# A change to a kernel

A Trainium2 kernel in raw Bass. Each change is traced through the code before it is run; then its result is given, and at the end why.

## The kernel

This version passes the check below. Parts that the changes do not touch are left out, as marked.

~~~python
from contextlib import ExitStack
import concourse.bass as bass
from concourse import mybir
F32 = mybir.dt.float32
BF16 = mybir.dt.bfloat16
ALU = mybir.AluOpType
ACT = mybir.ActivationFunctionType
X = mybir.AxisListType.X
RADD = bass.bass_isa.ReduceOp.add
RMAX = bass.bass_isa.ReduceOp.max
P = 128
B = 2
D = 128
C = 96
N = 512
T = N // P
# ... lines 17 to 23 left out
        self.engine, self.semaphore = engine, semaphore
# ... lines 25 to 38 left out
def wide(ap, n):
    return ap.unsqueeze(2).broadcast_to([ap.shape[0], ap.shape[1], n])
def build(nc, i, out):
    with ExitStack() as ctx:
        def sb(name, shape, dt=F32):
            return ctx.enter_context(nc.sbuf_tensor(name, shape, dt))
        def sem(name):
            return ctx.enter_context(nc.semaphore(name))
        PS = ctx.enter_context(nc.psum_tensor("PS", [P, 8, 512], F32))
        def bank(b):
            return PS[:, b, :]
        def quarters(b):
            return PS[:, b, :].rearrange("p (t d) -> p t d", t=4)
        x = sb("x", [P, T, D])
        xn = sb("xn", [P, T, D])
        xT = sb("xT", [P, N])
        ident = sb("ident", [P, P])
        identb = sb("identb", [P, P], BF16)
# ... lines 57 to 72 left out
        def place(at, shape):
            return place_in(room, at, shape)
        def place_weights(at, shape):
# ... lines 76 to 81 stand in the diff
        act_chain = sem("act_chain")
        pool_chain = sem("pool_chain")
        x_updated = sem("x_updated")
# ... lines 85 to 208 left out
        def act_copy(dst, src):
            return nc.scalar.activation(dst, src, ACT.Copy)
# ... lines 211 to 338 left out
        equal = sb("equal", [P, T, 16])
        first = sb("first", [P, T, 16])
        second = sb("second", [P, T, 16])
        chosen = sb("chosen", [P, T, 16])
        comb = sb("comb", [P, T, 16])
        most = sb("most", [P, T])
# ... lines 345 to 357 stand in the diff
                link(nc.vector.tensor_reduce(most[:], v[:, :, 0:E], X, ALU.max))
                link(nc.vector.tensor_tensor(equal[:, :, 0:E], v[:, :, 0:E], wide(most[:], E), ALU.is_equal))
# ... lines 360 to 373 left out
        def weights_dve(link, E, eps_of_all=0.0, eps=0.0):
# ... lines 375 to 385 left out
        we = place_weights(5888, [P, E1, D])
        weT = place_weights(6912, [P, E1, D])
        wg1 = sb("wg1", [P, E1])
# ... lines 389 to 398 stand in the diff
        l1_bias = sem("l1_bias")
        l1_y = sem("l1_y")
# ... lines 401 to 407 stand in the diff
                ins.then_inc(l1_we_turned, 1)
        def l1_prepare_act(act):
            for half in range(2):
                act.wait_ge(l1_we_turned, half + 1)
                act_copy(weT[:, 4 * half:4 * half + 4, :], quarters(half)).then_inc(l1_weT, 1)
        def l1_pe(pe):
# ... lines 414 to 420 stand in the diff
                nc.tensor.matmul(bank(g), xT[:, t * P:(t + 1) * P], weT[:, 4 * half:4 * half + 4, :],
# ... lines 422 to 430 left out
            for g in (6, 7):
                pe.wait_ge(l1_used, 1)
# ... lines 433 to 441 stand in the diff
            dve.wait_ge(gate_exp, 1)
# ... lines 443 to 465 left out
        wq2 = sb("wq2", [P, D])
        wk2 = sb("wk2", [C, D])
        wv2 = sb("wv2", [C, D])
        bq2 = sb("bq2", [P, 1])
        bk2 = sb("bk2", [P, 1])
        bv2 = sb("bv2", [P, D])
        queryT = sb("queryT", [P, N])
        keyT = place(4096, [P, M])
# ... lines 474 to 480 stand in the diff
# ... lines 481 to 487 left out
# ... lines 488 to 494 stand in the diff
                                 start=True, stop=True).then_inc(l2_kv_ps, 1)
            for half in range(2):
                for q in range(4):
                    k = 4 * half + q
                    ins = nc.tensor.matmul(bank(4 + half)[:, q * P:(q + 1) * P], ctxT[:, k * P:(k + 1) * P], wv2[:],
# ... lines 500 to 512 stand in the diff
                                        bv2[:].unsqueeze(1).broadcast_to([P, 4, D]), ALU.add).then_inc(l2_value, 1)
# ... lines 514 to 573 left out
        w1 = room2[:, 0:4096].rearrange("p (e c d) -> p e c d", e=E3, c=4)
        w1T = room2[:, 4096:8192].rearrange("p (e h) -> p e h", e=E3)
        wg3 = sb("wg3", [E3, D])
        wg3T = sb("wg3T", [P, E3])
        wo3 = sb("wo3", [P, H3])
        wo3T = sb("wo3T", [P, 2, D])
        bo3 = sb("bo3", [P, D])
        b1 = sb("b1", [E3, 2 * H3])
# ... lines 582 to 586 left out
        sig = place(4096, [P, T, H3])
# ... lines 588 to 599 stand in the diff
        l3_mixed = sem("l3_mixed")
        l3_turned = sem("l3_turned")
# ... lines 602 to 608 stand in the diff
            link(nc.vector.tensor_tensor(b1[:], b1[:], b1_mid[:], ALU.subtract))
# ... lines 610 to 616 stand in the diff
                ins = nc.tensor.transpose(bank(4)[:, (k + 1) * P:(k + 2) * P], wo3[:, k * P:(k + 1) * P], ident[:])
# ... lines 618 to 624 left out
        def l3_prepare_act(act):
# ... lines 626 to 628 left out
            for e in range(E3):
                act.wait_ge(l3_w_turned, e + 2)
                act_copy(w1T[:, e, :], bank(e % 4)).then_inc(l3_w, 1)
        def l3_pe(pe):
            pe.wait_ge(ln_xT, 4)
# ... lines 634 to 640 stand in the diff
                    pe.wait_ge(l3_used, T * e + (t + 1))
                    nc.tensor.matmul(bank(t), xT[:, t * P:(t + 1) * P], w1T[:, bass.ds(e, 1), :], start=True, stop=False)
                    nc.tensor.matmul(bank(t), ones3[:], b1_rows[:, bass.ds(e, 1), :], start=False, stop=True).then_inc(l3_hidden, 1)
# ... lines 644 to 654 left out
        def l3_act(act):
# ... lines 656 to 659 left out
            for k in range(2):
                act.wait_ge(l3_turned, k + 1)
                act_copy(mixedT[:, k, :], bank(4 + k)).then_inc(l3_mixedT, 1)
        def l3_dve(dve, link):
# ... lines 664 to 670 stand in the diff
# ... lines 671 to 722 left out
        ones = sb("ones", [P, P])
# ... lines 724 to 736 left out
        cat = sb("cat", [P, N + B])
# ... lines 738 to 744 stand in the diff
# ... lines 745 to 754 left out
        def l4_const_pool():
            for j, size in ((D2V, D * C), (IMG, D * D), (TXT, D * D), (ATT0, 64 * D), (ATT1, 64 * D), (FF1, F4 * 2 * D), (FF2, D * F4)):
# ... lines 757 to 767 stand in the diff
            nc.vector.tensor_reduce(abs_sum[0:64, ATT0:ATT1 + 1], wa4[:], X, ALU.add, apply_absolute_value=True).then_inc(l4_sums, 1)
# ... lines 769 to 817 left out
        def ints_dve(link, n, src, size, rows=P):
# ... lines 819 to 953 left out
        E5 = 16
        K5 = N // B
        S5 = float(D) ** -0.5
        proj5 = place_weights(0, [P, E5, 3 * D])
        oproj5 = place_weights(6144, [P, E5, D])
        sim5 = sb("sim5", [P, E5])
        squares5 = sb("squares5", [P, E5])
        norm5 = sb("norm5", [P, E5])
        gates5 = sb("gates5", [P, E5])
        xnorm5 = sb("xnorm5", [P, T])
        idle5 = sb("idle5", [P, T])
        parts5 = sb("parts5", [P, T, 3 * E5], BF16)
        comb5T = sb("comb5T", [P, N], BF16)
        pick5 = sb("pick5", [P, E5, P], BF16)
        scaled = place(4096, [P, 2, N])
        qkv5 = place(5120, [P, T, 3 * D])
        key5T = place(6656, [P, N])
# ... lines 971 to 978 stand in the diff
        l5_norm = sem("l5_norm")
        l5_gate = sem("l5_gate")
# ... lines 981 to 990 stand in the diff
# ... lines 991 to 996 left out
        def l5_const_pool(pool, link):
            link(nc.gpsimd.memset(pick5[:], 0.0))
# ... lines 999 to 1007 stand in the diff
            dve.wait_ge(l5_gate, 1)
            link(nc.vector.tensor_scalar(gates5[:], gates5[:], 1.0, None, ALU.add))
            link(nc.vector.reciprocal(gates5[:], gates5[:]))
            dve.wait_ge(l5_norm, 1)
            nc.vector.tensor_tensor(sim5[:], sim5[:], norm5[:], ALU.mult).then_inc(l5_sim, 1)
        def l5_sim_pe(pe):
            pe.wait_ge(l5_squares, 1)
# ... lines 1015 to 1021 stand in the diff
# ... lines 1022 to 1025 left out
        def l5_router_dve(dve, link):
            dve.wait_ge(ln_rows, 6 * T)
# ... lines 1028 to 1034 stand in the diff
            top2_dve(link, logits, E5)
# ... lines 1036 to 1044 left out
            for k in range(3):
                part = parts5[:, :, k * E5:(k + 1) * E5]
# ... lines 1047 to 1067 stand in the diff
                             start=True, stop=True).then_inc(l5_weight[phase], 1)
# ... lines 1069 to 1086 left out
        def l5_sum_dve(dve, phase, source):
            dve.sem_inc(l5_scaled[phase], 2)
            with dve.Fori(0, E5 // 2) as pair:
                for k in range(2):
                    dve.wait_ge(l5_weight[phase], 2 * pair + (k + 1))
# ... lines 1092 to 1098 stand in the diff
            pe.wait_ge(l5_qkv, 4)
# ... lines 1100 to 1148 left out
        J6 = D // H6
# ... lines 1150 to 1152 left out
        wq6 = sb("wq6", [P, D])
        wkv6 = sb("wkv6", [P, 2, C])
        wo6 = sb("wo6", [P, D])
        bq6 = sb("bq6", [P, 1])
        bk6 = sb("bk6", [P, 1])
        bkv6 = sb("bkv6", [P, 2 * D])
        bo6 = sb("bo6", [P, D])
# ... lines 1160 to 1177 left out
        o6_stack = room2[:, 0:512]
# ... lines 1179 to 1185 stand in the diff
        l6_k_ps = sem("l6_k_ps")
# ... lines 1187 to 1207 left out
        l6_o_stack = sem("l6_o_stack")
# ... lines 1209 to 1215 stand in the diff
            for k in range(2):
# ... lines 1217 to 1227 left out
        def l6_prepare_act(act):
            act.wait_ge(l6_w_turned, 1)
            b0 = bank(0)
            act_copy(wq6T[:].rearrange("p (j h) -> p j h", j=J6), b0[:, 0:P].rearrange("p (h j) -> p j h", j=J6)).then_inc(l6_w, 1)
            act_copy(wo6T[:], b0[:, P:2 * P]).then_inc(l6_w, 1)
            kv = b0[0:C, 2 * P:4 * P].rearrange("p (h s j) -> p s j h", s=2, j=J6)
# ... lines 1234 to 1240 stand in the diff
                act_copy(value6[:, 4 * half:4 * half + 4, :, :],
                         bank(3 + half).rearrange("p (k h j) -> p k h j", k=4, j=J6)).then_inc(l6_v_raw, 1)
        def split_parts(engine, link, parts, whole, done):
            for a in range(3):
                ins = engine.tensor_copy(parts[:, a, :], whole)
                if a < 2:
                    link(ins)
# ... lines 1248 to 1254 stand in the diff
            split_parts(nc.gpsimd, link, k6_parts, key6, l6_k_parts)
            pool.wait_ge(l6_v_raw, 2)
            bv = bkv6[:].rearrange("p (h s j) -> p s h j", s=2, j=J6)[:, 1]
            for k in range(MT):
                nc.gpsimd.tensor_tensor(value6[:, k, :, :], value6[:, k, :, :], bv, ALU.add).then_inc(l6_value, 1)
# ... lines 1260 to 1266 stand in the diff
                for b in range(3):
                    r = (3 * a + b) * J6
                    sp.dma_start(key6_stack[r:r + J6, :, :], k6_parts[:, b, :]).then_inc(l6_k_stack, 16)
# ... lines 1270 to 1284 left out
        def at(g):
            return g if isinstance(g, int) else bass.ds(g, 1)
# ... lines 1287 to 1316 left out
        def l6_head_pe(pe, g, first=False, turn=True, rows=True):
# ... lines 1318 to 1360 left out
        def l6_rows_dve(dve, g, first=False):
# ... lines 1362 to 1404 left out
        def l6_pool(pool):
# ... lines 1406 to 1409 left out
            with pool.Fori(1, H6) as g:
                for b in range(2):
                    half = slice(b * KT6, (b + 1) * KT6)
                    pool.wait_ge(l6_o_ps, 2 * g - (1 - b))
                    nc.gpsimd.tensor_copy(value_head[:, half, 0:J6], value6[:, half, bass.ds(g, 1), :].rearrange("p k a j -> p k (a j)")).then_inc(l6_value_head, 1)
# ... lines 1415 to 1420 stand in the diff
        w27 = [place_weights(1536 * s + 1024, [P, 4, D]) for s in range(2)]
# ... lines 1422 to 1445 stand in the diff
            sp.dma_start(w27[slot], w2).then_inc(l7_loaded[slot], 16)
        def l7_loads_sp(sp):
# ... lines 1448 to 1549 stand in the diff
        def row(v, n):
            return v.unsqueeze(0).broadcast_to([n, v.shape[0]])
        block = ctx.enter_context(nc.Block())
        @block.sync
        def _(sp):
# ... lines 1555 to 1558 left out
# ... lines 1559 to 1579 stand in the diff
# ... lines 1580 to 1594 left out
            for k, part in enumerate((b1_hi, b1_mid, b1_lo)):
# ... lines 1596 to 1614 stand in the diff
            sp.wait_ge(x_updated, T * 8)
# ... lines 1616 to 1618 left out
        def _(pool):
# ... lines 1620 to 1627 left out
            for n in range(1, 8):
# ... lines 1629 to 1631 left out
                if n == 5:
                    l5_xnorm_pool(pool)
# ... lines 1634 to 1639 stand in the diff
# ... lines 1640 to 1736 left out
~~~

## The check

Each version is built for the chip and then run in the instruction-level simulator with its race detector on. The run must end, and the outputs must be finite and agree with the reference within bounds. A version can fail by a data race, a semaphore race, a deadlock, NaN or inf, wrong values, a read of memory that it has not written, or a refusal by the build. The simulator fills memory that was never written with NaN and refuses most reads of bytes that still belong to an earlier tile.

## Change 1, to the kernel above

~~~diff
--- before.py
+++ after.py
@@ -76,6 +76,8 @@
             return place_in(weight_room, at, shape)
         x_loaded = sem("x_loaded")
         ctx_loaded = sem("ctx_loaded")
+        early_loaded = sem("early_loaded")
+        late_loaded = sem("late_loaded")
         ident_zero = sem("ident_zero")
         ident_done = sem("ident_done")
         dve_chain = sem("dve_chain")
@@ -345,13 +347,17 @@
         peak = sb("peak", [P, T])
         total = sb("total", [P, T])
         total2 = sb("total2", [P, T])
-        rev_done = sem("rev_done")
+        constants = sem("constants")
+        router_logits = sem("router_logits")
+        comb_parts = sem("comb_parts")
+        comb_parts_ps = sem("comb_parts_ps")
+        comb_rows = sem("comb_rows")
         gate_shifted = sem("gate_shifted")
         gate_exp = sem("gate_exp")
         def rev_pool():
             for e in range(16):
                 ins = nc.gpsimd.memset(rev[:, :, e], 16.0 - e)
-            ins.then_inc(rev_done, 1)
+            ins.then_inc(constants, 1)
         def top2_dve(link, values, E):
             v = values
             for pick in (first, second):
@@ -389,10 +395,8 @@
         bg1 = sb("bg1", [P, E1])
         be1 = sb("be1", [E1, D])
         combT = sb("combT", [16, N])
-        l1_loaded = sem("l1_loaded")
         l1_we_turned = sem("l1_we_turned")
         l1_weT = sem("l1_weT")
-        l1_logits = sem("l1_logits")
         l1_comb = sem("l1_comb")
         l1_combT_ps = sem("l1_combT_ps")
         l1_combT = sem("l1_combT")
@@ -401,7 +405,7 @@
         l1_used = sem("l1_used")
         l1_added = sem("l1_added")
         def l1_prepare_pe(pe):
-            pe.wait_ge(l1_loaded, 16 * 4)
+            pe.wait_ge(early_loaded, 16 * 15)
             for half in range(2):
                 for q in range(4):
                     ins = nc.tensor.transpose(bank(half)[:, q * P:(q + 1) * P], we[:, 4 * half + q, :], ident[:])
@@ -414,7 +418,7 @@
             pe.wait_ge(ln_xT, 2)
             for t in range(T):
                 ins = nc.tensor.matmul(bank(6)[:, t * E1:(t + 1) * E1], xT[:, t * P:(t + 1) * P], wg1[:], start=True, stop=True)
-            ins.then_inc(l1_logits, 1)
+            ins.then_inc(router_logits, 1)
             pe.wait_ge(l1_weT, 2)
             for g in range(6):
                 half, t = g // T, g % T
@@ -433,9 +437,9 @@
                 nc.tensor.matmul(bank(g - 6), xT[:, (g % T) * P:(g % T + 1) * P], weT[:, 4:8, :],
                                  start=True, stop=True).then_inc(l1_y, 1)
         def l1_dve(dve, link):
-            dve.wait_ge(l1_loaded, 16 * 4)
-            dve.wait_ge(rev_done, 1)
-            dve.wait_ge(l1_logits, 1)
+            dve.wait_ge(early_loaded, 16 * 15)
+            dve.wait_ge(constants, 1)
+            dve.wait_ge(router_logits, 1)
             link(nc.vector.tensor_tensor(logits[:, :, 0:E1], bank(6)[:, 0:T * E1].rearrange("p (t e) -> p t e", t=T),
                                          bg1[:].unsqueeze(1).broadcast_to([P, T, E1]), ALU.add))
             shift_dve(link, logits, E1)
@@ -474,7 +478,6 @@
         value = place(5120, [P, MT, D])
         att = place(0, [P, T, KB])
         attT = place(2048, [P, T, KB]).rearrange("p t (k q) -> p t k q", q=P)
-        l2_loaded = sem("l2_loaded")
         l2_kv_ps = sem("l2_kv_ps")
         l2_keyT = sem("l2_keyT")
         l2_value = sem("l2_value")
@@ -488,7 +491,7 @@
         att_copied = sem("att_copied")
         att_out = sem("att_out")
         def l2_prepare_pe(pe):
-            pe.wait_ge(l2_loaded, 16 * 6)
+            pe.wait_ge(early_loaded, 16 * 15)
             pe.wait_ge(x_updated, 2 * T)
             for half in range(2):
                 nc.tensor.matmul(bank(2 + half), wk2[:], ctxT[:, half * 512:(half + 1) * 512],
@@ -500,13 +503,13 @@
                                            start=True, stop=True)
                 ins.then_inc(l2_kv_ps, 1)
         def l2_prepare_act(act):
-            act.wait_ge(l2_loaded, 16 * 6)
+            act.wait_ge(early_loaded, 16 * 15)
             for half in range(2):
                 act.wait_ge(l2_kv_ps, half + 1)
                 nc.scalar.activation(keyT[:, half * 512:(half + 1) * 512], bank(2 + half), ACT.Identity,
                                      bias=bk2[:]).then_inc(l2_keyT, 1)
         def l2_prepare_dve(dve):
-            dve.wait_ge(l2_loaded, 16 * 6)
+            dve.wait_ge(early_loaded, 16 * 15)
             for half in range(2):
                 dve.wait_ge(l2_kv_ps, half + 3)
                 nc.vector.tensor_tensor(value[:, 4 * half:4 * half + 4, :], quarters(4 + half),
@@ -588,12 +591,10 @@
         gated = place(5120, [P, T, H3])
         mixed = place(6144, [P, T, H3])
         mixedT = place(7168, [P, 2, N])
-        l3_loaded = sem("l3_loaded")
         l3_b1_parts = sem("l3_b1_parts")
         l3_b1_rows = sem("l3_b1_rows")
         l3_w_turned = sem("l3_w_turned")
         l3_w = sem("l3_w")
-        l3_logits = sem("l3_logits")
         l3_hidden = sem("l3_hidden")
         l3_sig = sem("l3_sig")
         l3_used = sem("l3_used")
@@ -602,7 +603,7 @@
         l3_mixedT = sem("l3_mixedT")
         l3_out = sem("l3_out")
         def l3_parts_dve(dve, link):
-            dve.wait_ge(l3_loaded, 16 * 5)
+            dve.wait_ge(early_loaded, 16 * 15)
             link(nc.vector.tensor_copy(b1_hi[:], b1[:]))
             link(nc.vector.tensor_tensor(b1[:], b1[:], b1_hi[:], ALU.subtract))
             link(nc.vector.tensor_copy(b1_mid[:], b1[:]))
@@ -610,7 +611,7 @@
             nc.vector.memset(ones3[:], 1.0)
             nc.vector.tensor_copy(b1_lo[:], b1[:]).then_inc(l3_b1_parts, 1)
         def l3_prepare_pe(pe):
-            pe.wait_ge(l3_loaded, 16 * 5)
+            pe.wait_ge(early_loaded, 16 * 15)
             pe.wait_ge(x_updated, 3 * T)
             nc.tensor.transpose(bank(4)[:, 0:E3], wg3[:], ident[0:E3, 0:E3])
             for k in range(2):
@@ -634,7 +635,7 @@
             pe.wait_ge(l3_w, 2 + E3)
             for t in range(T):
                 ins = nc.tensor.matmul(bank(6)[:, t * E3:(t + 1) * E3], xT[:, t * P:(t + 1) * P], wg3T[:], start=True, stop=True)
-            ins.then_inc(l3_logits, 1)
+            ins.then_inc(router_logits, 1)
             pe.wait_ge(l3_b1_rows, 16 * 3)
             with pe.Fori(0, E3) as e:
                 for t in range(T):
@@ -664,7 +665,7 @@
             dve.sem_inc(l3_used, T)
             for t in range(T):
                 nc.vector.memset(mixed[:, t, :], 0.0).then_inc(l3_mixed, 1)
-            dve.wait_ge(l3_logits, 1)
+            dve.wait_ge(router_logits, 2)
             link(nc.vector.tensor_copy(logits[:, :, 0:E3], bank(6)[:, 0:T * E3].rearrange("p (t e) -> p t e", t=T)))
             shift_dve(link, logits, E3)
             dve.wait_ge(gate_exp, 2)
@@ -738,7 +739,6 @@
         hid4 = place(6144, [P, 4, N])
         l4_loaded = sem("l4_loaded")
         l4_ba = sem("l4_ba")
-        l4_const = sem("l4_const")
         l4_sums = sem("l4_sums")
         l4_sums_ps = sem("l4_sums_ps")
         l4_ternary = sem("l4_ternary")
@@ -757,11 +757,11 @@
                 nc.gpsimd.memset(one_over[:, j:j + 1], 1.0 / size)
             nc.gpsimd.memset(abs_sum[:], 0.0)
             nc.gpsimd.memset(part_max[:], 0.0)
-            nc.gpsimd.memset(ones[:], 1.0).then_inc(l4_const, 1)
+            nc.gpsimd.memset(ones[:], 1.0).then_inc(constants, 1)
         WEIGHTS4 = ((wd4, td4, D2V, P), (wi4, ti4, IMG, P), (wt4, tt4, TXT, P), (wf14, tf14, FF1, P), (wf24, tf24, FF2, P))
         def l4_ternary_dve(dve, link):
             dve.wait_ge(l4_loaded, 16 * 17)
-            dve.wait_ge(l4_const, 1)
+            dve.wait_ge(constants, 2)
             for w, _, j, rows in WEIGHTS4:
                 axis = mybir.AxisListType.XY if w is wf14 else X
                 nc.vector.tensor_reduce(abs_sum[:, j:j + 1], w[:], axis, ALU.add, apply_absolute_value=True)
@@ -971,8 +971,6 @@
         o5 = place(7168, [P, T, D])
         o5T = place(7680, [P, N])
         junk5 = place(8192, [P, T, D])
-        l5_loaded = sem("l5_loaded")
-        l5_pick = sem("l5_pick")
         l5_squares = sem("l5_squares")
         l5_norm_ps = sem("l5_norm_ps")
         l5_norm2 = sem("l5_norm2")
@@ -981,10 +979,6 @@
         l5_xsum = sem("l5_xsum")
         l5_xnorm = sem("l5_xnorm")
         l5_sim = sem("l5_sim")
-        l5_logits = sem("l5_logits")
-        l5_parts = sem("l5_parts")
-        l5_parts_ps = sem("l5_parts_ps")
-        l5_combT = sem("l5_combT")
         l5_weight = [sem("l5_weight"), sem("l5_weight_o")]
         l5_scaled = [sem("l5_scaled"), sem("l5_scaled_o")]
         l5_used = [sem("l5_used"), sem("l5_used_o")]
@@ -999,9 +993,9 @@
             for k in range(3):
                 link(nc.gpsimd.affine_select(out=pick5[:], in_=pick5[:], compare_op=ALU.not_equal, fill=1.0, base=-E5 * k,
                                              pattern=[[-1, E5], [0, P]], channel_multiplier=1))
-            nc.gpsimd.memset(comb5T[:], 0.0).then_inc(l5_pick, 1)
+            nc.gpsimd.memset(comb5T[:], 0.0).then_inc(constants, 1)
         def l5_sim_dve(dve, link):
-            dve.wait_ge(l5_loaded, 16 * 6)
+            dve.wait_ge(late_loaded, 16 * 14)
             nc.vector.tensor_tensor(squares5[:], sim5[:], sim5[:], ALU.mult).then_inc(l5_squares, 1)
             dve.wait_ge(l5_norm_ps, 1)
             nc.vector.tensor_scalar(norm5[:], bank(5)[:, 0:E5], 1e-24, None, ALU.max).then_inc(l5_norm2, 1)
@@ -1015,7 +1009,7 @@
             pe.wait_ge(x_updated, 5 * T)
             nc.tensor.matmul(bank(5)[:, 0:E5], ones[:], squares5[:], start=True, stop=True).then_inc(l5_norm_ps, 1)
         def l5_sim_act(act):
-            act.wait_ge(l5_loaded, 16 * 6)
+            act.wait_ge(late_loaded, 16 * 14)
             nc.scalar.activation(gates5[:], gates5[:], ACT.Exp, scale=-1.0).then_inc(l5_gate, 1)
         def l5_norm_pool(pool):
             pool.wait_ge(l5_norm2, 1)
@@ -1028,7 +1022,7 @@
             link(nc.vector.tensor_tensor(junk5[:], xn[:], xn[:], ALU.mult))
             link(nc.vector.tensor_reduce(xnorm5[:], junk5[:], X, ALU.add))
             nc.vector.tensor_scalar(xnorm5[:], xnorm5[:], 1e-24, None, ALU.max).then_inc(l5_xsum, 1)
-            dve.wait_ge(l5_logits, 1)
+            dve.wait_ge(router_logits, 3)
             dve.wait_ge(l5_xnorm, 1)
             link(nc.vector.tensor_tensor(logits[:], bank(6)[:, 0:T * E5].rearrange("p (t e) -> p t e", t=T), wide(xnorm5[:], E5), ALU.mult))
             link(nc.vector.tensor_tensor(logits[:], logits[:], gates5[:].unsqueeze(1).broadcast_to([P, T, E5]), ALU.subtract))
@@ -1047,21 +1041,21 @@
                 link(nc.vector.tensor_copy(part, comb[:]))
                 if k < 2:
                     link(nc.vector.tensor_tensor(comb[:], comb[:], part, ALU.subtract))
-            dve.sem_inc(l5_parts, 1)
-            dve.wait_ge(l5_parts_ps, 1)
-            dve.wait_ge(l5_pick, 1)
-            nc.vector.tensor_copy(comb5T[0:3 * E5, :], bank(5).bitcast(BF16)[0:3 * E5, 0:N]).then_inc(l5_combT, 1)
+            dve.sem_inc(comb_parts, 1)
+            dve.wait_ge(comb_parts_ps, 1)
+            dve.wait_ge(constants, 3)
+            nc.vector.tensor_copy(comb5T[0:3 * E5, :], bank(5).bitcast(BF16)[0:3 * E5, 0:N]).then_inc(comb_rows, 1)
         def l5_router_pe(pe):
             pe.wait_ge(ln_xT, 6)
             pe.wait_ge(l5_sim, 1)
             for t in range(T):
                 ins = nc.tensor.matmul(bank(6)[:, t * E5:(t + 1) * E5], xT[:, t * P:(t + 1) * P], sim5[:], start=True, stop=True)
-            ins.then_inc(l5_logits, 1)
+            ins.then_inc(router_logits, 1)
             l6_prepare_pe(pe)
-            pe.wait_ge(l5_parts, 1)
+            pe.wait_ge(comb_parts, 1)
             for t in range(T):
                 ins = nc.tensor.transpose(bank(5).bitcast(BF16)[0:3 * E5, t * P:(t + 1) * P], parts5[:, t, :], identb[:])
-            ins.then_inc(l5_parts_ps, 1)
+            ins.then_inc(comb_parts_ps, 1)
         def l5_weight_pe(pe, phase, e, static, slot):
             pe.wait_ge(l5_scaled[phase], e + 1)
             nc.tensor.matmul(bank(4 + slot), pick5[:, e, :] if static else pick5[:, bass.ds(e, 1), :], comb5T[:],
@@ -1092,7 +1086,7 @@
                     dve.wait_ge(l5_used[phase], 2 * pair + (k + 1))
                     nc.vector.tensor_tensor(scaled[:, k, :], source[:], bank(4 + k), ALU.mult).then_inc(l5_scaled[phase], 1)
         def l5_pe(pe):
-            pe.wait_ge(l5_combT, 1)
+            pe.wait_ge(comb_rows, 1)
             pe.wait_ge(l6_v_raw, 2)
             pe.sem_inc(l5_used[0], 2)
             l5_sum_pe(pe, 0)
@@ -1179,7 +1173,6 @@
         sum6_stack = room2[:, 512:1024]
         inv6 = room2[:, 1024:1536]
         o6T = room2[:, 1536:2048]
-        l6_loaded = sem("l6_loaded")
         l6_wo_order = sem("l6_wo_order")
         l6_w_turned = sem("l6_w_turned")
         l6_w = sem("l6_w")
@@ -1209,7 +1202,7 @@
         l6_oT = sem("l6_oT")
         l6_y = sem("l6_y")
         def l6_prepare_pe(pe):
-            pe.wait_ge(l6_loaded, 16 * 7)
+            pe.wait_ge(late_loaded, 16 * 14)
             nc.tensor.transpose(bank(0)[:, 0:P], wq6[:], ident[:])
             pe.wait_ge(l6_wo_order, 1)
             nc.tensor.transpose(bank(0)[:, P:2 * P], wo6T[:], ident[:])
@@ -1234,7 +1227,7 @@
             act_copy(wk6T[:].rearrange("p (j h) -> p j h", j=J6), kv[:, 0]).then_inc(l6_w, 1)
             act_copy(wv6T[:].rearrange("p (h j) -> p j h", j=J6), kv[:, 1]).then_inc(l6_w, 1)
             act.wait_ge(l6_k_ps, 1)
-            act.wait_ge(l6_loaded, 16 * 7)
+            act.wait_ge(late_loaded, 16 * 14)
             nc.scalar.activation(key6.rearrange("p (b n) -> p b n", b=2), PS[:, 1:3, :], ACT.Identity, bias=bk6[:]).then_inc(l6_key, 1)
             act.wait_ge(l6_v_ps, 1)
             for half in range(2):
@@ -1248,7 +1241,7 @@
                     link(engine.tensor_tensor(whole, whole, parts[:, a, :], ALU.subtract))
             ins.then_inc(done, 1)
         def l6_prepare_pool(pool, link):
-            pool.wait_ge(l6_loaded, 16 * 7)
+            pool.wait_ge(late_loaded, 16 * 14)
             nc.gpsimd.tensor_copy(wo6T[:].rearrange("p (j h) -> p j h", j=J6),
                                   wo6[:].rearrange("p (h j) -> p j h", j=J6)).then_inc(l6_wo_order, 1)
             pool.wait_ge(l6_key, 1)
@@ -1260,7 +1253,7 @@
             nc.gpsimd.memset(value_head[:, :, J6:2 * J6], 1.0).then_inc(l6_value, 1)
         def l6_k_stack_sp(sp):
             sp.wait_ge(x_updated, 5 * T)
-            sp.wait_ge(l7_const, 1)
+            sp.wait_ge(constants, 4)
             sp.dma_start(key6_stack[R6:R6 + 3, :, :], onesb[0:3, :].unsqueeze(1).broadcast_to([3, P, P])).then_inc(l6_k_stack, 16)
             sp.wait_ge(l6_k_parts, 1)
             for a in range(3):
@@ -1415,6 +1408,7 @@
         E7 = 8
         F7 = 512
         CAP7 = 160
+        NS7 = CAP7 - P
         wr7 = sb("wr7", [P, E7])
         w17 = [place_weights(1536 * s, [P, F7]) for s in range(2)]
         w37 = [place_weights(1536 * s + 512, [P, F7]) for s in range(2)]
@@ -1422,24 +1416,42 @@
         chosen7 = sb("chosen7", [P, T, E7], BF16)
         earlier7 = sb("earlier7", [P, P], BF16)
         onesb = sb("onesb", [P, P], BF16)
-        silu7 = place(0, [P, 2, N])
-        hiddenT7 = place(1024, [P, 2 * 4, N]).rearrange("p (s c) n -> p s c n", s=2)
-        l7_const = sem("l7_const")
-        l7_router_loaded = sem("l7_router_loaded")
+        place7 = sb("place7", [P, T, E7])
+        places7b = sb("places7b", [P, T, E7], BF16)
+        slot7 = sb("slot7", [P, 2])
+        gather7 = place(0, [P, T, CAP7])
+        x7T = place(640, [P, CAP7])
+        silu7 = place(800, [P, 2, 2 * CAP7])
+        hidden7T = place(1440, [P, 4, CAP7])
+        spread7 = place(2080, [P, 4, N]).rearrange("p (s c) n -> p s c n", s=2)
+        y7 = place(4128, [P, 2, D])
+        out7T = place(4384, [P, N])
+        place7T = place(4896, [P, N // 2]).bitcast(BF16)
+        places7 = place(5152, [P, CAP7])
+        token_place7 = place(5376, [P, N])
         l7_loaded = [sem("l7_loaded_even"), sem("l7_loaded_odd")]
-        l7_logits = sem("l7_logits")
+        l7_zero = sem("l7_zero")
         l7_chosen = sem("l7_chosen")
         l7_before = sem("l7_before")
+        l7_gather = sem("l7_gather")
+        l7_x_ps = sem("l7_x_ps")
+        l7_x = sem("l7_x")
+        l7_broad = sem("l7_broad")
+        l7_token_place = sem("l7_token_place")
+        l7_spread = sem("l7_spread")
         l7_h = sem("l7_h")
         l7_silu = sem("l7_silu")
         l7_hidden = sem("l7_hidden")
+        l7_y_ps = sem("l7_y_ps")
         l7_y = sem("l7_y")
-        l7_added = sem("l7_added")
+        l7_out = sem("l7_out")
+        l7_outT = sem("l7_outT")
+        l7_turned = sem("l7_turned")
         def l7_const_pool(pool, link):
             link(nc.gpsimd.memset(earlier7[:], 1.0))
             link(nc.gpsimd.affine_select(out=earlier7[:], in_=earlier7[:], compare_op=ALU.is_gt, fill=0.0, base=0,
                                          pattern=[[1, P]], channel_multiplier=-1))
-            nc.gpsimd.memset(onesb[:], 1.0).then_inc(l7_const, 1)
+            nc.gpsimd.memset(onesb[:], 1.0).then_inc(constants, 1)
         def l7_load(sp, w1, w3, w2, slot):
             sp.dma_start(w17[slot], w1).then_inc(l7_loaded[slot], 16)
             sp.dma_start(w37[slot], w3).then_inc(l7_loaded[slot], 16)
@@ -1448,102 +1460,177 @@
             W1, W3 = i["L3_ffn_W1"], i["L3_ffn_W3"]
             W2 = i["L3_ffn_W2"].rearrange("e (c p) d -> e p c d", p=P)
             sp.wait_ge(x_updated, 6 * T)
-            l7_load(sp, W1[0], W3[0], W2[0], 0)
+            for e in range(2):
+                l7_load(sp, W1[e], W3[e], W2[e], e)
             with sp.Fori(0, E7 // 2 - 1) as pair:
                 for k in range(2):
-                    sp.wait_ge(l7_added, 2 * pair + (k + 2))
-                    e = 2 * pair + (k + 1)
+                    sp.wait_ge(l7_y_ps, 2 * pair + (k + 1))
+                    e = 2 * pair + (k + 2)
                     l7_load(sp, W1[bass.ds(e, 1)].rearrange("a d f -> d (a f)"), W3[bass.ds(e, 1)].rearrange("a d f -> d (a f)"),
-                            W2[bass.ds(e, 1)].rearrange("a p c d -> p (a c) d"), 1 - k)
-            sp.wait_ge(l7_added, E7)
-            l7_load(sp, W1[E7 - 1], W3[E7 - 1], W2[E7 - 1], 1)
+                            W2[bass.ds(e, 1)].rearrange("a p c d -> p (a c) d"), k)
         def l7_router_pe(pe):
             pe.wait_ge(ln_xT, 8)
-            pe.wait_ge(l7_router_loaded, 16)
+            pe.wait_ge(late_loaded, 16 * 14)
             for t in range(T):
                 ins = nc.tensor.matmul(bank(6)[:, t * E7:(t + 1) * E7], xT[:, t * P:(t + 1) * P], wr7[:], start=True, stop=True)
-            ins.then_inc(l7_logits, 1)
+            ins.then_inc(router_logits, 1)
+            pe.wait_ge(constants, 4)
+            nc.tensor.matmul(bank(7)[:, 0:P], onesb[:], earlier7[:], start=True, stop=True)
+            nc.tensor.matmul(bank(7)[:, P:P + 1], earlier7[:], onesb[:, 0:1], start=True, stop=True)
             pe.wait_ge(l7_chosen, 1)
-            pe.wait_ge(l7_const, 1)
-            for t in range(T):
-                cols = bank(6)[:, t * E7:(t + 1) * E7]
+            for t in range(T):
+                cols = bank(7)[:, 2 * P + t * E7:2 * P + (t + 1) * E7]
                 for u in range(t):
                     nc.tensor.matmul(cols, onesb[:], chosen7[:, u, :], start=(u == 0), stop=False)
                 ins = nc.tensor.matmul(cols, earlier7[:], chosen7[:, t, :], start=(t == 0), stop=True)
             ins.then_inc(l7_before, 1)
+            pe.wait_ge(comb_parts, 2)
+            b5 = bank(5).bitcast(BF16)
+            for t in range(T):
+                nc.tensor.transpose(b5[0:3 * E5, t * P:(t + 1) * P], parts5[:, t, :], identb[:])
+                ins = nc.tensor.transpose(b5[0:E7, N + t * P:N + (t + 1) * P], places7b[:, t, :], identb[:])
+            ins.then_inc(comb_parts_ps, 1)
         def l7_router_dve(dve, link):
-            dve.wait_ge(l7_logits, 1)
+            dve.wait_ge(router_logits, 4)
             link(nc.vector.tensor_scalar(logits[:, :, 0:E7], bank(6)[:, 0:T * E7].rearrange("p (t e) -> p t e", t=T),
                                          1e4, -1e4, ALU.min, ALU.max))
             shift_dve(link, logits, E7)
             top2_dve(link, logits, E7)
             nc.vector.tensor_copy(chosen7[:], chosen[:, :, 0:E7]).then_inc(l7_chosen, 1)
+            dve.wait_ge(l7_before, 1)
+            before = bank(7)[:, 2 * P:2 * P + T * E7].rearrange("p (t e) -> p t e", t=T)
+            link(nc.vector.scalar_tensor_tensor(out=place7[:], in0=before, scalar=1.0, in1=chosen[:, :, 0:E7],
+                                                op0=ALU.add, op1=ALU.mult))
+            link(nc.vector.tensor_scalar(places7[:, 0:P], bank(7)[:, 0:P], 1.0, None, ALU.add))
+            link(nc.vector.tensor_scalar(places7[:, P:CAP7], bank(7)[:, 0:NS7], float(P + 1), None, ALU.add))
+            l7_gather_dve(dve, 0, first=True)
+            for c in range(2):
+                link(nc.vector.tensor_scalar(slot7[:, c:c + 1], bank(7)[:, P:P + 1], float(c * P + 1), None, ALU.add))
             dve.wait_ge(gate_exp, 4)
             weights_dve(link, E7, eps=1e-12)
-            dve.wait_ge(l7_before, 1)
-            link(nc.vector.tensor_scalar(equal[:, :, 0:E7], bank(6)[:, 0:T * E7].rearrange("p (t e) -> p t e", t=T), float(CAP7), None, ALU.is_lt))
-            link(nc.vector.tensor_tensor(comb[:, :, 0:E7], comb[:, :, 0:E7], equal[:, :, 0:E7], ALU.mult))
-        def l7_chunk_pe(pe, e, slot, c, loads):
-            if c == 0:
-                pe.wait_ge(l7_loaded[slot], 48 * loads)
-            pe.wait_ge(l7_hidden, 4 * e + (c + 1))
-            b = 2 * (c % 2)
-            nc.tensor.matmul(bank(b), w17[slot][:, c * P:(c + 1) * P], xT[:], start=True, stop=True)
-            nc.tensor.matmul(bank(b + 1), w37[slot][:, c * P:(c + 1) * P], xT[:], start=True, stop=True).then_inc(l7_h, 1)
-        def l7_out_pe(pe, e, slot):
-            pe.wait_ge(l7_hidden, 4 * e + 6)
-            pe.wait_ge(l7_added, e + 1)
-            for t in range(T):
+            for k in range(3):
+                part = parts5[:, :, k * E5:k * E5 + E7]
+                link(nc.vector.tensor_copy(part, comb[:, :, 0:E7]))
+                if k < 2:
+                    link(nc.vector.tensor_tensor(comb[:, :, 0:E7], comb[:, :, 0:E7], part, ALU.subtract))
+            nc.vector.tensor_copy(places7b[:], place7[:]).then_inc(comb_parts, 1)
+            dve.wait_ge(comb_parts_ps, 2)
+            dve.wait_ge(l7_zero, 1)
+            b5 = bank(5).bitcast(BF16)
+            nc.vector.tensor_copy(comb5T[0:3 * E5, :], b5[0:3 * E5, 0:N]).then_inc(comb_rows, 1)
+            nc.vector.tensor_copy(place7T[0:E7, :], b5[0:E7, N:2 * N]).then_inc(comb_rows, 1)
+        def l7_broad_pe(pe, e):
+            nc.tensor.matmul(bank(5), pick5[:, at(e), :], place7T, start=True, stop=True)
+            nc.tensor.matmul(bank(6), pick5[:, at(e), :], comb5T[:], start=True, stop=True).then_inc(l7_broad, 1)
+        def l7_x_pe(pe, e):
+            pe.wait_ge(l7_gather, e + 1)
+            for t in range(T):
+                ins = nc.tensor.matmul(bank(0)[:, 2 * CAP7:3 * CAP7], xn[:, t, :], gather7[:, t, :], start=(t == 0), stop=(t == T - 1))
+            ins.then_inc(l7_x_ps, 1)
+        def l7_spread_pe(pe, e, slot, first=False, last=False):
+            pe.wait_ge(l7_y, 2 * e + 2)
+            pe.wait_ge(l7_spread, e + 1)
+            nc.tensor.matmul(bank(7), y7[:, 0, :], spread7[:, slot, 0, :], start=first, stop=False)
+            ins = nc.tensor.matmul(bank(7), y7[0:NS7, 1, :], spread7[0:NS7, slot, 1, :], start=False, stop=last)
+            if last:
+                ins.then_inc(l7_out, 1)
+        def l7_expert_pe(pe, e, slot, loads, first=False, second=False, last=False):
+            pe.wait_ge(l7_x, e + 1)
+            pe.wait_ge(l7_loaded[slot], 48 * loads)
+            for p in range(2):
+                for half, w in enumerate((w17, w37)):
+                    for c in range(2):
+                        chunk = (2 * p + c) * P
+                        ins = nc.tensor.matmul(bank(2 * p + half)[:, c * CAP7:(c + 1) * CAP7], w[slot][:, chunk:chunk + P], x7T,
+                                               start=True, stop=True)
+                ins.then_inc(l7_h, 1)
+            if not first:
+                l7_spread_pe(pe, e - 1, 1 - slot, first=second)
+            if not last:
+                pe.wait_ge(l7_spread, e + 1)
+                l7_broad_pe(pe, e + 1)
+                pe.wait_ge(l7_silu, 2 * e + 1)
+                l7_x_pe(pe, e + 1)
+            pe.wait_ge(l7_hidden, 2 * e + 2)
+            for s, n in enumerate((P, NS7)):
                 for c in range(4):
-                    ins = nc.tensor.matmul(bank(4 + slot)[:, t * P:(t + 1) * P], hiddenT7[:, slot, c, t * P:(t + 1) * P],
-                                           w27[slot][:, c, :], start=(c == 0), stop=(c == 3))
-            ins.then_inc(l7_y, 1)
+                    ins = nc.tensor.matmul(bank(4)[0:n, s * D:(s + 1) * D], hidden7T[:, c, s * P:s * P + n], w27[slot][:, c, :],
+                                           start=(c == 0), stop=(c == 3))
+            ins.then_inc(l7_y_ps, 1)
         def l7_pe(pe):
-            for c in range(4):
-                l7_chunk_pe(pe, 0, 0, c, 1)
-            with pe.Fori(0, E7 // 2 - 1) as pair:
+            l7_x_pe(pe, 0)
+            pe.wait_ge(comb_rows, 3)
+            l7_broad_pe(pe, 0)
+            l7_expert_pe(pe, 0, 0, 1, first=True)
+            l7_expert_pe(pe, 1, 1, 1, second=True)
+            with pe.Fori(1, E7 // 2 - 1) as pair:
                 for k in range(2):
-                    e = 2 * pair + (k + 1)
-                    l7_chunk_pe(pe, e, 1 - k, 0, pair + (k + 1))
-                    l7_out_pe(pe, 2 * pair + k, k)
-                    for c in range(1, 4):
-                        l7_chunk_pe(pe, e, 1 - k, c, pair + (k + 1))
-            l7_chunk_pe(pe, E7 - 1, 1, 0, E7 // 2)
-            l7_out_pe(pe, E7 - 2, 0)
-            for c in range(1, 4):
-                l7_chunk_pe(pe, E7 - 1, 1, c, E7 // 2)
-            l7_out_pe(pe, E7 - 1, 1)
+                    l7_expert_pe(pe, 2 * pair + k, k, pair + 1)
+            l7_expert_pe(pe, E7 - 2, 0, E7 // 2)
+            l7_expert_pe(pe, E7 - 1, 1, E7 // 2, last=True)
+            l7_spread_pe(pe, E7 - 1, 1, last=True)
+            pe.wait_ge(l7_outT, 1)
+            for t in range(T):
+                ins = nc.tensor.transpose(bank(4)[:, t * P:(t + 1) * P], out7T[:, t * P:(t + 1) * P], ident[:])
+            ins.then_inc(l7_turned, 1)
+        def l7_pool(pool):
+            pool.wait_ge(x_updated, 7 * T)
+            nc.gpsimd.memset(place7T, 0.0).then_inc(l7_zero, 1)
+        def l7_x_act(act, e):
+            act.wait_ge(l7_x_ps, e + 1)
+            act_copy(x7T, bank(0)[:, 2 * CAP7:3 * CAP7]).then_inc(l7_x, 1)
+        def l7_place_act(act, e):
+            act.wait_ge(l7_broad, e + 1)
+            act_copy(token_place7, bank(5)).then_inc(l7_token_place, 1)
+        def l7_expert_act(act, e, last=False):
+            for p in range(2):
+                act.wait_ge(l7_h, 2 * e + (p + 1))
+                nc.scalar.activation(silu7[:, p, :], bank(2 * p)[:, 0:2 * CAP7], ACT.Silu).then_inc(l7_silu, 1)
+            if not last:
+                l7_place_act(act, e + 1)
+                l7_x_act(act, e + 1)
+            act.wait_ge(l7_y_ps, e + 1)
+            for s, n in enumerate((P, NS7)):
+                act_copy(y7[0:n, s, :], bank(4)[0:n, s * D:(s + 1) * D]).then_inc(l7_y, 1)
         def l7_act(act):
-            with act.Fori(0, E7) as e:
-                for c in range(4):
-                    act.wait_ge(l7_h, 4 * e + (c + 1))
-                    nc.scalar.activation(silu7[:, c % 2, :], bank(2 * (c % 2)), ACT.Silu).then_inc(l7_silu, 1)
-        def l7_hidden_dve(dve, e, slot):
-            for c in range(4):
-                dve.wait_ge(l7_silu, 4 * e + (c + 1))
-                nc.vector.tensor_tensor(hiddenT7[:, slot, c, :], silu7[:, c % 2, :], bank(2 * (c % 2) + 1), ALU.mult).then_inc(l7_hidden, 1)
-        def l7_add_dve(dve, e, static, slot, last):
-            dve.wait_ge(l7_y, e + 1)
-            dve.wait_ge(l7_added, e + 2)
-            for t in range(T):
-                ins = nc.vector.scalar_tensor_tensor(out=x[:, t, :], in0=quarters(4 + slot)[:, t, :],
-                                                     scalar=comb[:, t, e:e + 1] if static else comb[:, t, bass.ds(e, 1)],
-                                                     in1=x[:, t, :], op0=ALU.mult, op1=ALU.add)
-                if last:
-                    ins.then_inc(x_updated, 1)
-            if not last:
-                ins.then_inc(l7_added, 1)
+            l7_x_act(act, 0)
+            l7_place_act(act, 0)
+            with act.Fori(0, E7 - 1) as e:
+                l7_expert_act(act, e)
+            l7_expert_act(act, E7 - 1, last=True)
+        def l7_gather_dve(dve, e, first=False):
+            if not first:
+                dve.wait_ge(l7_x_ps, e)
+            mine = place7[:, :, at(e):at(e) + 1] if isinstance(e, int) else place7[:, :, at(e)]
+            nc.vector.tensor_tensor(gather7, places7.unsqueeze(1).broadcast_to([P, T, CAP7]), mine.broadcast_to([P, T, CAP7]),
+                                    ALU.is_equal).then_inc(l7_gather, 1)
+        def l7_spread_dve(dve, e, slot):
+            dve.wait_ge(l7_token_place, e + 1)
+            for s, n in enumerate((P, NS7)):
+                ins = nc.vector.scalar_tensor_tensor(out=spread7[0:n, slot, s, :], in0=token_place7[0:n, :], scalar=slot7[0:n, s:s + 1],
+                                                     in1=bank(6)[0:n, :], op0=ALU.is_equal, op1=ALU.mult)
+            ins.then_inc(l7_spread, 1)
+        def l7_hidden_dve(dve, e):
+            for p in range(2):
+                dve.wait_ge(l7_silu, 2 * e + (p + 1))
+                nc.vector.tensor_tensor(hidden7T[:, 2 * p:2 * p + 2, :], silu7[:, p, :].rearrange("p (c n) -> p c n", c=2),
+                                        bank(2 * p + 1)[:, 0:2 * CAP7].rearrange("p (c n) -> p c n", c=2), ALU.mult).then_inc(l7_hidden, 1)
         def l7_dve(dve):
-            dve.sem_inc(l7_hidden, 2)
-            dve.sem_inc(l7_added, 2)
-            l7_hidden_dve(dve, 0, 0)
+            l7_spread_dve(dve, 0, 0)
             with dve.Fori(0, E7 // 2 - 1) as pair:
                 for k in range(2):
-                    l7_hidden_dve(dve, 2 * pair + (k + 1), 1 - k)
-                    l7_add_dve(dve, 2 * pair + k, False, k, False)
-            l7_hidden_dve(dve, E7 - 1, 1)
-            l7_add_dve(dve, E7 - 2, True, 0, False)
-            l7_add_dve(dve, E7 - 1, True, 1, True)
+                    l7_gather_dve(dve, 2 * pair + (k + 1))
+                    l7_hidden_dve(dve, 2 * pair + k)
+                    l7_spread_dve(dve, 2 * pair + (k + 1), 1 - k)
+            l7_gather_dve(dve, E7 - 1)
+            l7_hidden_dve(dve, E7 - 2)
+            l7_spread_dve(dve, E7 - 1, 1)
+            l7_hidden_dve(dve, E7 - 1)
+            dve.wait_ge(l7_out, 1)
+            nc.vector.tensor_copy(out7T, bank(7)).then_inc(l7_outT, 1)
+            dve.wait_ge(l7_turned, 1)
+            for t in range(T):
+                nc.vector.tensor_tensor(x[:, t, :], x[:, t, :], quarters(4)[:, t, :], ALU.add).then_inc(x_updated, 1)
         x_dram = i["x"].rearrange("b (t p) d -> p (b t) d", p=P)
         out_dram = out.rearrange("b (t p) d -> p (b t) d", p=P)
         ctx_dram = i["ctx_768"].rearrange("b (t p) c -> p (b t) c", p=P)
@@ -1559,21 +1646,21 @@
             sp.dma_start(wv[:], i["L0_xattn_Wv"]).then_inc(l0_loaded, 16)
             sp.dma_start(wout[:], i["L0_xattn_Wout"].rearrange("(h p) d -> p h d", p=P)).then_inc(l0_loaded, 16)
             sp.dma_start(bout[:], row(i["L0_xattn_bout"], P)).then_inc(l0_loaded, 16)
-            sp.dma_start(we[:], i["L0_ffn_We"].rearrange("e o i -> o e i")).then_inc(l1_loaded, 16)
-            sp.dma_start(wg1[:], i["L0_ffn_Wg"]).then_inc(l1_loaded, 16)
-            sp.dma_start(bg1[:], row(i["L0_ffn_bg"], P)).then_inc(l1_loaded, 16)
-            sp.dma_start(be1[:], i["L0_ffn_be"]).then_inc(l1_loaded, 16)
-            sp.dma_start(wq2[:], i["L1_xattn_Wq"]).then_inc(l2_loaded, 16)
-            sp.dma_start(wk2[:], i["L1_xattn_Wk"]).then_inc(l2_loaded, 16)
-            sp.dma_start(wv2[:], i["L1_xattn_Wv"]).then_inc(l2_loaded, 16)
-            sp.dma_start(bq2[:], i["L1_xattn_bq"].unsqueeze(1)).then_inc(l2_loaded, 16)
-            sp.dma_start(bk2[:], i["L1_xattn_bk"].unsqueeze(1)).then_inc(l2_loaded, 16)
-            sp.dma_start(bv2[:], row(i["L1_xattn_bv"], P)).then_inc(l2_loaded, 16)
-            sp.dma_start(b1[:], i["L1_ffn_b1"]).then_inc(l3_loaded, 16)
-            sp.dma_start(wg3[:], i["L1_ffn_Wg"]).then_inc(l3_loaded, 16)
-            sp.dma_start(wo3[:], i["L1_ffn_Wo"]).then_inc(l3_loaded, 16)
-            sp.dma_start(bo3[:], row(i["L1_ffn_bo"], P)).then_inc(l3_loaded, 16)
-            sp.dma_start(w1[:], i["L1_ffn_W1"].rearrange("e (c p) d -> p e c d", p=P)).then_inc(l3_loaded, 16)
+            sp.dma_start(we[:], i["L0_ffn_We"].rearrange("e o i -> o e i")).then_inc(early_loaded, 16)
+            sp.dma_start(wg1[:], i["L0_ffn_Wg"]).then_inc(early_loaded, 16)
+            sp.dma_start(bg1[:], row(i["L0_ffn_bg"], P)).then_inc(early_loaded, 16)
+            sp.dma_start(be1[:], i["L0_ffn_be"]).then_inc(early_loaded, 16)
+            sp.dma_start(wq2[:], i["L1_xattn_Wq"]).then_inc(early_loaded, 16)
+            sp.dma_start(wk2[:], i["L1_xattn_Wk"]).then_inc(early_loaded, 16)
+            sp.dma_start(wv2[:], i["L1_xattn_Wv"]).then_inc(early_loaded, 16)
+            sp.dma_start(bq2[:], i["L1_xattn_bq"].unsqueeze(1)).then_inc(early_loaded, 16)
+            sp.dma_start(bk2[:], i["L1_xattn_bk"].unsqueeze(1)).then_inc(early_loaded, 16)
+            sp.dma_start(bv2[:], row(i["L1_xattn_bv"], P)).then_inc(early_loaded, 16)
+            sp.dma_start(b1[:], i["L1_ffn_b1"]).then_inc(early_loaded, 16)
+            sp.dma_start(wg3[:], i["L1_ffn_Wg"]).then_inc(early_loaded, 16)
+            sp.dma_start(wo3[:], i["L1_ffn_Wo"]).then_inc(early_loaded, 16)
+            sp.dma_start(bo3[:], row(i["L1_ffn_bo"], P)).then_inc(early_loaded, 16)
+            sp.dma_start(w1[:], i["L1_ffn_W1"].rearrange("e (c p) d -> p e c d", p=P)).then_inc(early_loaded, 16)
             sp.dma_start(wd4[:], i["L2_xattn_W_d2v"]).then_inc(l4_loaded, 16)
             sp.dma_start(wi4[:], i["L2_xattn_W_img"]).then_inc(l4_loaded, 16)
             sp.dma_start(wt4[:], i["L2_xattn_W_txt"]).then_inc(l4_loaded, 16)
@@ -1596,19 +1683,19 @@
                 sp.dma_start(b1_rows[k:k + 1, :, :], part[:]).then_inc(l3_b1_rows, 16)
             sp.wait_ge(x_updated, 2 * T)
             for k, name in enumerate(("q", "k", "v")):
-                sp.dma_start(proj5[:, :, k * D:(k + 1) * D], i[f"L2_ffn_{name}_proj"].rearrange("e c h -> c e h")).then_inc(l5_loaded, 16)
-            sp.dma_start(oproj5[:], i["L2_ffn_o_proj"].rearrange("e h c -> h e c")).then_inc(l5_loaded, 16)
-            sp.dma_start(sim5[:], i["L2_ffn_sim_matrix"]).then_inc(l5_loaded, 16)
-            sp.dma_start(gates5[:], row(i["L2_ffn_gates"], P)).then_inc(l5_loaded, 16)
-            sp.dma_start(wq6[:], i["L3_xattn_Wq"]).then_inc(l6_loaded, 16)
-            sp.dma_start(wkv6[:], i["L3_xattn_Wkv"].rearrange("(k p) c -> p k c", p=P)).then_inc(l6_loaded, 16)
-            sp.dma_start(wo6[:], i["L3_xattn_Wo"]).then_inc(l6_loaded, 16)
+                sp.dma_start(proj5[:, :, k * D:(k + 1) * D], i[f"L2_ffn_{name}_proj"].rearrange("e c h -> c e h")).then_inc(late_loaded, 16)
+            sp.dma_start(oproj5[:], i["L2_ffn_o_proj"].rearrange("e h c -> h e c")).then_inc(late_loaded, 16)
+            sp.dma_start(sim5[:], i["L2_ffn_sim_matrix"]).then_inc(late_loaded, 16)
+            sp.dma_start(gates5[:], row(i["L2_ffn_gates"], P)).then_inc(late_loaded, 16)
+            sp.dma_start(wq6[:], i["L3_xattn_Wq"]).then_inc(late_loaded, 16)
+            sp.dma_start(wkv6[:], i["L3_xattn_Wkv"].rearrange("(k p) c -> p k c", p=P)).then_inc(late_loaded, 16)
+            sp.dma_start(wo6[:], i["L3_xattn_Wo"]).then_inc(late_loaded, 16)
             with nc.allow_non_contiguous_dma(reason="128 elements, in the features' new order"):
-                sp.dma_start(bq6[:], i["L3_xattn_bq"].rearrange("(h j) -> j h", j=J6)).then_inc(l6_loaded, 16)
-                sp.dma_start(bk6[:], i["L3_xattn_bkv"].rearrange("(h s j) -> s j h", s=2, j=J6)[0]).then_inc(l6_loaded, 16)
-            sp.dma_start(bkv6[:], row(i["L3_xattn_bkv"], P)).then_inc(l6_loaded, 16)
-            sp.dma_start(bo6[:], row(i["L3_xattn_bo"], P)).then_inc(l6_loaded, 16)
-            sp.dma_start(wr7[:], i["L3_ffn_Wr"]).then_inc(l7_router_loaded, 16)
+                sp.dma_start(bq6[:], i["L3_xattn_bq"].rearrange("(h j) -> j h", j=J6)).then_inc(late_loaded, 16)
+                sp.dma_start(bk6[:], i["L3_xattn_bkv"].rearrange("(h s j) -> s j h", s=2, j=J6)[0]).then_inc(late_loaded, 16)
+            sp.dma_start(bkv6[:], row(i["L3_xattn_bkv"], P)).then_inc(late_loaded, 16)
+            sp.dma_start(bo6[:], row(i["L3_xattn_bo"], P)).then_inc(late_loaded, 16)
+            sp.dma_start(wr7[:], i["L3_ffn_Wr"]).then_inc(late_loaded, 16)
             l6_k_stack_sp(sp)
             l6_sp(sp)
             l7_loads_sp(sp)
@@ -1634,6 +1721,8 @@
                     l6_prepare_pool(pool, link)
                 if n == 6:
                     l6_pool(pool)
+                if n == 7:
+                    l7_pool(pool)
                 if n == 4:
                     for k in range(6):
                         whole_max_pool(pool, k)
~~~

### Trace

1. Hunks, in order.
 - `early_loaded`, `late_loaded` replace the per-layer load semaphores for layers 1–3 and 5–7.
 - `constants`, `router_logits`, `comb_parts`, `comb_parts_ps`, `comb_rows` are shared across layers; `rev_done`, `l4_const`, `l5_pick`, `l7_const` and the `*_logits` go.
 - Layers 1–6 change waits only.
 - Layer 7 is rewritten to gather 160 slots per expert. New: `place7`, `places7b`, `slot7` and room slices up to 5888, all eight PSUM banks, eleven new semaphores.
 - SP preloads both weight slots; pool gains `l7_pool`; the DMA lines rename their semaphores.

2. Load counts. Early DMAs: we, wg1, bg1, be1 (4), six for layer 2, five for layer 3, total 15, against `16 * 15`. Late: three proj5, oproj5, sim5, gates5 (6), wq6, wkv6, wo6, bq6, bk6, bkv6, bo6 (7), wr7 (1), total 14. Every wait is for the full sum, so partial completions cannot satisfy it. The printed issues of each set have no SP wait between them, so waiting for all cannot block one.

3. Shared counters. `router_logits` is raised by PE in layers 1, 3, 5, 7 and awaited at 1, 2, 3, 4. `comb_parts` and `comb_parts_ps` reach 1 then 2. `comb_rows` is 1 in layer 5, plus two in layer 7, matching `pe.wait_ge(comb_rows, 3)`. `constants` needs the pool order rev, l4, l5, l7; the calling lines are left out. Semaphores created: 7 plus 11; removed: 18. The count is unchanged.

4. Room ranges in fp32 columns: gather7 0–640, x7T 640–800, silu7 800–1440, hidden7T 1440–2080, spread7 2080–4128, y7 4128–4384, out7T 4384–4896, place7T 4896–5152, places7 5152–5312, token_place7 5376–5888. None overlap. Earlier layers place up to 8192 and beyond, so they fit.

5. Do the place numbers come out right? earlier7[p,j] is 1 for p<j. `onesb` against it gives j on every partition, so places7 is 1..128, then 129..160 from `float(P + 1)`. `earlier7` against one ones column gives p, so slot7 is p+1 and p+129. place7 is (before+1)·chosen, 0 when not chosen; slots start at 1. The old test before<160 equals place≤160, so dropping the mask on comb changes nothing. In bf16, integers to 256 are exact, and larger ones round to no value below 256.

6. pick5 has ones at rows e, 16+e, 32+e. parts5 columns 8–15 of each part keep finite layer-5 data, which e<8 never selects. comb5T rows above 48 were zeroed. place7T could hold stale rows: `nc.gpsimd.memset(place7T, 0.0).then_inc(l7_zero, 1)` runs after `x_updated` 7T, and DVE waits `l7_zero` before writing rows 0–7. Rows 16+e and 32+e are zero, so the broadcast is the place alone.

7. Router PSUM. In bank 7 each group finishes before the next `start=True`. The Trainium skill's PSUM page says first_mm clears bits, not data, so columns 0–128 survive the later starts. DVE reads bank 7 only after `l7_before`. The bf16 transposes fill 2·512 bf16 columns of bank 5, exactly 2 KiB, in even aligned runs, and do not accumulate.

8. Expert 0. PE writes x into bank 0 columns 320–480 after `l7_gather` 1; ACT copies it, `l7_x`=1. `comb_rows` 3 means DVE has left bank 5, so broad(0) may write banks 5 and 6. ACT copies bank 5, `l7_token_place`=1; DVE's spread(0) reads bank 6, `l7_spread`=1. PE fills banks 0–3, `l7_h`=2, then waits `l7_spread` 1, writes broad(1), waits `l7_silu` 1 and starts x(1). Is bank 0 still being read? Only ACT's first Silu reads it, and silu 1 closes that. DVE gather(1) waits `l7_x_ps` 1, already met, so x(1) gets `l7_gather` 2. Hidden reaches 2 and y(0) follows.

9. Expert 1. `l7_x` 2 is met by ACT's x(1), which precedes its y copy. Spread(0) waits `l7_y` 2 and `l7_spread` 1 and starts bank 7's group. `l7_spread` 2 needs token_place 2, raised in ACT's iteration 0. No cycle appears.

10. Reuse at a middle trip, e=3 (pair 1, k=1). The loads argument pair+1=2 matches the second load of slot 1, issued by SP after `l7_y_ps` 2. Spread7 slot 1: DVE rewrites it for e=3 after token_place 4, hence after broad(3), which PE issues in expert 2 behind spread(1). Matmuls complete in order by the TensorE page, so the old read is over. token_place7 is rewritten after `l7_broad`, itself behind `l7_spread`. y7 and bank 4 alternate: PE's spread(e−1) waits `l7_y` 2e before the next y matmuls. hidden7T is rewritten only after silu, which follows `l7_h` issued behind the previous y matmuls. silu7 and banks 1–3 are protected by `l7_hidden` 2e+2.

11. Tail. The DVE loop covers hidden 0–5 and spread 1–6, then gather 7, hidden 6, spread 7, hidden 7. PE runs e=2..5 in its loop, then 6 and 7 with loads 4. SP loads e=2..7, three more per slot. Spread(7) waits `l7_y` 16; ACT makes 8·2. Bank 7 is started once, in spread(0), and closed in spread(7), with no other write between. `l7_out` then gates DVE; the transposes overwrite bank 4 after `l7_y` 16. Four `x_updated` increments give 32.

12. Operands. `scalar_tensor_tensor` takes one PSUM input each time; GpSimd touches only SBUF. y7[32:128,1] and the matching spread rows are never written and never read, because every use is cut to `0:NS7`. Matmul outputs stay within one bank. place7, places7 and slot7 pass through `link` before their DVE readers.

13. Does gathering from xn match the xT used before? The lines making xT are left out; layer 5 already normalises xT logits with xn's squares, consistent with one being the other's transpose. The last layer-6 readers of banks 4–7 are also unseen.

14. No printed line leads to a failure. The riskiest new accesses are the bank 0 x columns beside the hidden chunks, closed by `pe.wait_ge(l7_silu, 2 * e + 1)` and `pe.wait_ge(l7_x, e + 1)`, and spread7's slot reuse, closed through `l7_broad`. The forecast is a pass; what remains is the unseen pool order and layer-6 bank use.

Verdict before the run: it passes the check (chance of passing: 82 in 100).

### Result

The version passed the check.

## Why change 1 passed

A near version was refused by the build:

~~~text
AssertionError: tensor_tensor on nc.gpsimd: is_equal with in0 dt.float32, in1 dt.float32 and out dt.float32 has no Pool-engine datapath: with a floating-point out the Pool engine runs only pow, or add, subtract and mult on floating-point inputs (neuron-cc: NCC_IBIR766 "the Pool engine only supports pow/add/subtract/mult for float TensorTensor", or NCC_IXCG966 / NCC_IXCG083 when in0 is a 32- or 64-bit integer); use nc.vector.tensor_tensor
  line 1817, in kernel: build(nc, given, out)
  line 1698, in build: @block.gpsimd
  line 1718, in _: l7_pool(pool)
  line 1580, in l7_pool: nc.gpsimd.tensor_tensor(gather7, numbers, wide(place7[:, :, 0], CAP7), ALU.is_equal).then_inc(l7_gather, 1)
~~~

From that version to this one (the hunks that bear on the fault; 2 others are left out):

~~~diff
--- before.py
+++ after.py
@@ -1501,9 +1502,9 @@
             link(nc.vector.scalar_tensor_tensor(out=place7[:], in0=before, scalar=1.0, in1=chosen[:, :, 0:E7],
                                                 op0=ALU.add, op1=ALU.mult))
-            nc.vector.tensor_scalar(places7[:, 0:P], bank(7)[:, 0:P], 1.0, None, ALU.add)
+            link(nc.vector.tensor_scalar(places7[:, 0:P], bank(7)[:, 0:P], 1.0, None, ALU.add))
             link(nc.vector.tensor_scalar(places7[:, P:CAP7], bank(7)[:, 0:NS7], float(P + 1), None, ALU.add))
-            dve.sem_inc(l7_place, 1)
+            l7_gather_dve(dve, 0, first=True)
             for c in range(2):
-                nc.vector.tensor_scalar(slot7[:, c:c + 1], bank(7)[:, P:P + 1], float(c * P + 1), None, ALU.add)
+                link(nc.vector.tensor_scalar(slot7[:, c:c + 1], bank(7)[:, P:P + 1], float(c * P + 1), None, ALU.add))
             dve.wait_ge(gate_exp, 4)
             weights_dve(link, E7, eps=1e-12)
@@ -1576,14 +1577,10 @@
             pool.wait_ge(x_updated, 7 * T)
             nc.gpsimd.memset(place7T, 0.0).then_inc(l7_zero, 1)
-            pool.wait_ge(l7_place, 1)
-            numbers = places7.unsqueeze(1).broadcast_to([P, T, CAP7])
-            nc.gpsimd.tensor_tensor(gather7, numbers, wide(place7[:, :, 0], CAP7), ALU.is_equal).then_inc(l7_gather, 1)
-            with pool.Fori(1, E7) as e:
-                pool.wait_ge(l7_x_ps, e)
-                nc.gpsimd.tensor_tensor(gather7, numbers, place7[:, :, bass.ds(e, 1)].broadcast_to([P, T, CAP7]),
-                                        ALU.is_equal).then_inc(l7_gather, 1)
         def l7_x_act(act, e):
             act.wait_ge(l7_x_ps, e + 1)
             act_copy(x7T, bank(0)[:, 2 * CAP7:3 * CAP7]).then_inc(l7_x, 1)
+        def l7_place_act(act, e):
+            act.wait_ge(l7_broad, e + 1)
+            act_copy(token_place7, bank(5)).then_inc(l7_token_place, 1)
         def l7_expert_act(act, e, last=False):
             for p in range(2):
@@ -1597,11 +1595,18 @@
         def l7_act(act):
             l7_x_act(act, 0)
+            l7_place_act(act, 0)
             with act.Fori(0, E7 - 1) as e:
                 l7_expert_act(act, e)
             l7_expert_act(act, E7 - 1, last=True)
+        def l7_gather_dve(dve, e, first=False):
+            if not first:
+                dve.wait_ge(l7_x_ps, e)
+            mine = place7[:, :, at(e):at(e) + 1] if isinstance(e, int) else place7[:, :, at(e)]
+            nc.vector.tensor_tensor(gather7, places7.unsqueeze(1).broadcast_to([P, T, CAP7]), mine.broadcast_to([P, T, CAP7]),
+                                    ALU.is_equal).then_inc(l7_gather, 1)
         def l7_spread_dve(dve, e, slot):
-            dve.wait_ge(l7_broad, e + 1)
+            dve.wait_ge(l7_token_place, e + 1)
             for s, n in enumerate((P, NS7)):
-                ins = nc.vector.scalar_tensor_tensor(out=spread7[0:n, slot, s, :], in0=bank(5)[0:n, :], scalar=slot7[0:n, s:s + 1],
+                ins = nc.vector.scalar_tensor_tensor(out=spread7[0:n, slot, s, :], in0=token_place7[0:n, :], scalar=slot7[0:n, s:s + 1],
                                                      in1=bank(6)[0:n, :], op0=ALU.is_equal, op1=ALU.mult)
             ins.then_inc(l7_spread, 1)
@@ -1615,6 +1620,8 @@
             with dve.Fori(0, E7 // 2 - 1) as pair:
                 for k in range(2):
+                    l7_gather_dve(dve, 2 * pair + (k + 1))
                     l7_hidden_dve(dve, 2 * pair + k)
                     l7_spread_dve(dve, 2 * pair + (k + 1), 1 - k)
+            l7_gather_dve(dve, E7 - 1)
             l7_hidden_dve(dve, E7 - 2)
             l7_spread_dve(dve, E7 - 1, 1)
~~~

The easiest place to break was which engine builds the 0/1 gather matrix. `l7_gather_dve` issues it as `nc.vector.tensor_tensor(gather7, ...` with `ALU.is_equal`, float32 in and out. The near version issued the same comparison as `nc.gpsimd.tensor_tensor(gather7, numbers, ...)`, and the build stopped there. The deciding rule comes from the message: with a floating-point out, a `tensor_tensor` on Pool runs only pow, or add, subtract and mult on floating-point inputs.

The move also changes the ordering. `places7` and `place7` now reach gather(0) on the same engine through `link(...)`, where the near version used `dve.sem_inc(l7_place, 1)`. Later gathers wait with `dve.wait_ge(l7_x_ps, e)`, where the near version had `pool.wait_ge(l7_x_ps, e)`, so `gather7` is not overwritten while expert e−1's matmuls read it. Gather(e) stands before hidden(e−1) on the Vector queue, and its wait needs only x(e−1), so no cycle forms.

The near version had a second danger: `in0=bank(5)[0:n, :]` with `in1=bank(6)[0:n, :]`. The Trainium skill's PSUM page says that a second PSUM tensor input of a VectorE instruction is read as zeros. That is not run, since the build had already stopped. Here `in0=token_place7[0:n, :]` is SBUF, filled by ACT and awaited through `l7_token_place`.

On a chip. No chip run of this version is shown, and a pass in the simulator leaves that open.

The trace in hindsight. The forecast was right. Steps 8 to 12 carry the pass. Step 12 closes the two-PSUM-input danger but tests GpSimd only for SBUF access; no step asks whether the engine of `is_equal` allows it, the point the near run exposes.

False: step 1, "Layers 1–6 change waits only"; increments change too, such as `ins.then_inc(router_logits, 1)` in `l1_pe`. Loose rather than false is step 8, "Only ACT's first Silu reads it": ACT's copy into `x7T` reads bank 0 too, but `pe.wait_ge(l7_x, e + 1)` has closed it by then, so the step's answer holds.

The counts 15, 14, 7 plus 11 against 18, and 32 recount correctly. Step 3's pool order and step 13's `xn` against `xT` rested on left-out lines; the pass settles both for the simulator's run.

To carry over. When an elementwise comparison is placed on an engine, check that the engine runs that op for those dtypes in that instruction (the message bars a float `tensor_tensor` with `is_equal` on Pool), and that a VectorE instruction has at most one PSUM tensor input.
